# Hand-scheduled two-layer adaLN/FFN kernel: synchronisation of the column-sum evacuation, where VectorE and ScalarE share PSUM banks

A Trainium2 kernel in raw Bass, reviewed for correctness before it was run.

## The reference

~~~python
import numpy as np
import jax
import jax.numpy as jnp
def _softmax(x, axis=-1):
    return jax.nn.softmax(x, axis=axis)
def _gelu(x):
    return jax.nn.gelu(x, approximate=True)
def _silu(x):
    return jax.nn.silu(x)
def _sigmoid(x):
    return jax.nn.sigmoid(x)
def _layernorm(x, axis=-1, eps=1e-05):
    m = jnp.mean(x, axis=axis, keepdims=True)
    v = jnp.var(x, axis=axis, keepdims=True)
    return (x - m) / jnp.sqrt(v + eps)
def _scatter_add(tgt, idx, src, axis=0):
    return tgt.at[idx].add(src)
def _segment_sum(src, seg, n):
    return jax.ops.segment_sum(src, seg, n)
kernel_name = 'mk_adaln_ffn_d2_seqx_r4_dd6d52'
def setup_inputs(seed: int=0):
    np.random.seed(seed)
    _w = jnp.asarray
    def _rec_inputs():
        import jax
        import jax.numpy as jnp
        _rk = jax.random.key(seed)
        x = -0.000125 + 0.9999 * jax.random.normal(jax.random.fold_in(_rk, 1), (128, 64, 1024), jnp.float32)
        _lenS = 64 - jax.random.randint(jax.random.fold_in(_rk, 7), (128,), 0, max(1, 64 // 4) + 1, jnp.int32)
        _lenS2 = 64 - jax.random.randint(jax.random.fold_in(_rk, 8), (128,), 0, max(1, 64 // 4) + 1, jnp.int32)
        cond_128 = 0.0061147 + 1.02565 * jax.random.normal(jax.random.fold_in(_rk, 11), (128, 128), jnp.float32)
        fside_S_0 = -0.022604 + 0.987366 * jax.random.normal(jax.random.fold_in(_rk, 12), (64,), jnp.float32)
        return (x, cond_128, fside_S_0)
    x, cond_128, fside_S_0 = _rec_inputs()
    def _L0_cond_setup():
        import jax, jax.numpy as jnp
        import numpy as np
        K = 8
        T = 1.0
        D_EMBD = 128
        IN_C = 64
        OUT_C = 64
        BS = 32
        H = 1024
        HID = 128
        key = jax.random.key(seed)
        ks = jax.random.split(key, 10)
        s = lambda fan_in: 1.0 / np.sqrt(fan_in)
        return {'x': jax.random.normal(ks[0], (BS, IN_C, H), dtype=jnp.float32), 'embedding': jax.random.normal(ks[1], (BS, D_EMBD), dtype=jnp.float32), 'W0': jax.random.normal(ks[2], (D_EMBD, HID), dtype=jnp.float32) * s(D_EMBD), 'b0': jnp.zeros((HID,), dtype=jnp.float32), 'W1': jax.random.normal(ks[3], (HID, HID), dtype=jnp.float32) * s(HID), 'b1': jnp.zeros((HID,), dtype=jnp.float32), 'W2': jax.random.normal(ks[4], (HID, K), dtype=jnp.float32) * s(HID), 'b2': jnp.zeros((K,), dtype=jnp.float32), 'weight': jax.random.normal(ks[5], (K, OUT_C, IN_C, 1), dtype=jnp.float32) * s(IN_C), 'bias_k': jax.random.normal(ks[6], (K, OUT_C), dtype=jnp.float32) * 0.1}
    _L0_cond_all = _L0_cond_setup()
    _L0_cond_in = {k: v for k, v in _L0_cond_all.items() if k in ('W0', 'b0', 'W1', 'b1', 'W2', 'b2', 'weight', 'bias_k')}
    del _L0_cond_all
    def _L0_ffn_setup():
        import jax, jax.numpy as jnp
        import numpy as np
        D_OUT, D_IN, RANK = (1024, 1024, 128)
        BATCH, SEQ = (4, 512)
        key = jax.random.key(seed)
        kx, ka, kb, kc = jax.random.split(key, 4)
        x = jax.random.normal(kx, (BATCH, SEQ, D_IN), dtype=jnp.float32)
        A = jax.random.normal(ka, (D_OUT, RANK), dtype=jnp.float32) * (1.0 / np.sqrt(RANK))
        B = jax.random.normal(kb, (D_IN, RANK), dtype=jnp.float32) * (1.0 / np.sqrt(D_IN))
        bias = jax.random.normal(kc, (D_OUT,), dtype=jnp.float32)
        return {'x': x, 'A': A, 'B': B, 'bias': bias}
    _L0_ffn_all = _L0_ffn_setup()
    _L0_ffn_in = {k: v for k, v in _L0_ffn_all.items() if k in ('A', 'B', 'bias')}
    del _L0_ffn_all
    def _L1_cond_setup():
        import jax, jax.numpy as jnp
        import numpy as np
        from jax import lax
        N, C_IN, L = (32, 64, 1024)
        C_OUT, K, GROUPS = (64, 9, 4)
        C_DIM, PAD, STRIDE = (128, 4, 1)
        key = jax.random.key(seed)
        k1, k2, k3, k4, k5 = jax.random.split(key, 5)
        x = jax.random.normal(k1, (N, C_IN, L), dtype=jnp.float32)
        c = jax.random.normal(k2, (N, C_DIM), dtype=jnp.float32)
        weight = jax.random.normal(k3, (C_OUT, C_IN // GROUPS, K), dtype=jnp.float32)
        c_weight = jax.random.normal(k4, (C_OUT, C_DIM), dtype=jnp.float32)
        bias = jax.random.normal(k5, (C_OUT,), dtype=jnp.float32)
        return {'x': x, 'c': c, 'weight': weight, 'c_weight': c_weight, 'bias': bias}
    _L1_cond_all = _L1_cond_setup()
    _L1_cond_in = {k: v for k, v in _L1_cond_all.items() if k in ('weight', 'c_weight')}
    del _L1_cond_all
    def _L1_ffn_setup():
        import jax, jax.numpy as jnp
        import numpy as np
        NUM_EXPERTS = 4
        HIDDEN = 1024
        RANK = 8
        ALPHA = 8.0
        SCALE = ALPHA / RANK
        key = jax.random.key(seed)
        ks = jax.random.split(key, 6)
        B, T, H, E, R = (4, 1024, HIDDEN, NUM_EXPERTS, RANK)
        x = jax.random.normal(ks[0], (B, T, H), dtype=jnp.float32)
        W_up = jax.random.normal(ks[1], (H, H), dtype=jnp.float32) / np.sqrt(H)
        gate_w = jax.random.normal(ks[2], (E, H), dtype=jnp.float32) / np.sqrt(H)
        expert_bias = jnp.zeros((E,), dtype=jnp.float32)
        lora_A = jax.random.normal(ks[3], (E, R, H), dtype=jnp.float32) / np.sqrt(H)
        lora_B = jax.random.normal(ks[4], (E, H, R), dtype=jnp.float32) * 0.01
        return {'x': x, 'W_up': W_up, 'gate_w': gate_w, 'expert_bias': expert_bias, 'lora_A': lora_A, 'lora_B': lora_B}
    _L1_ffn_all = _L1_ffn_setup()
    _L1_ffn_in = {k: v for k, v in _L1_ffn_all.items() if k in ('W_up', 'gate_w', 'expert_bias', 'lora_A', 'lora_B')}
    del _L1_ffn_all
    return {'x': x, 'cond_128': cond_128, 'fside_S_0': fside_S_0, 'L0_cond_W0': _L0_cond_in['W0'], 'L0_cond_b0': _L0_cond_in['b0'], 'L0_cond_W1': _L0_cond_in['W1'], 'L0_cond_b1': _L0_cond_in['b1'], 'L0_cond_W2': _L0_cond_in['W2'], 'L0_cond_b2': _L0_cond_in['b2'], 'L0_cond_weight': _L0_cond_in['weight'], 'L0_cond_bias_k': _L0_cond_in['bias_k'], 'L0_ffn_A': _L0_ffn_in['A'], 'L0_ffn_B': _L0_ffn_in['B'], 'L0_ffn_bias': _L0_ffn_in['bias'], 'L1_cond_weight': _L1_cond_in['weight'], 'L1_cond_c_weight': _L1_cond_in['c_weight'], 'L1_ffn_W_up': _L1_ffn_in['W_up'], 'L1_ffn_gate_w': _L1_ffn_in['gate_w'], 'L1_ffn_expert_bias': _L1_ffn_in['expert_bias'], 'L1_ffn_lora_A': _L1_ffn_in['lora_A'], 'L1_ffn_lora_B': _L1_ffn_in['lora_B']}
def reference(x, cond_128, fside_S_0, L0_cond_W0, L0_cond_b0, L0_cond_W1, L0_cond_b1, L0_cond_W2, L0_cond_b2, L0_cond_weight, L0_cond_bias_k, L0_ffn_A, L0_ffn_B, L0_ffn_bias, L1_cond_weight, L1_cond_c_weight, L1_ffn_W_up, L1_ffn_gate_w, L1_ffn_expert_bias, L1_ffn_lora_A, L1_ffn_lora_B):
    import jax
    import jax.numpy as jnp
    def _L0_cond_ref(x, embedding, W0, b0, W1, b1, W2, b2, weight, bias_k):
        import jax, jax.numpy as jnp
        import numpy as np
        K = 8
        T = 1.0
        D_EMBD = 128
        IN_C = 64
        OUT_C = 64
        BS = 32
        H = 1024
        HID = 128
        h = jax.nn.gelu(embedding @ W0 + b0, approximate=False)
        h = jax.nn.gelu(h @ W1 + b1, approximate=False)
        att = jax.nn.softmax((h @ W2 + b2) / T, axis=-1)
        agg_w = jnp.einsum('bk,koi->boi', att, weight[..., 0])
        agg_b = att @ bias_k
        out = jnp.einsum('boi,bih->boh', agg_w, x) + agg_b[:, :, None]
        return out
    def _L0_ffn_ref(x, A, B, bias):
        import jax, jax.numpy as jnp
        import numpy as np
        D_OUT, D_IN, RANK = (1024, 1024, 128)
        BATCH, SEQ = (4, 512)
        weight = A @ B.T
        out = jnp.einsum('bsd,od->bso', x, weight) + bias
        return out
    def _L1_cond_ref(x, c, weight, c_weight, bias):
        import jax, jax.numpy as jnp
        import numpy as np
        from jax import lax
        N, C_IN, L = (32, 64, 1024)
        C_OUT, K, GROUPS = (64, 9, 4)
        C_DIM, PAD, STRIDE = (128, 4, 1)
        out = lax.conv_general_dilated(x, weight, window_strides=(STRIDE,), padding=[(PAD, PAD)], dimension_numbers=('NCH', 'OIH', 'NCH'), feature_group_count=GROUPS)
        ctx = jnp.einsum('nd,od->no', c, c_weight)
        out = out + ctx[:, :, None] + bias[None, :, None]
        return out
    def _L1_ffn_ref(x, W_up, gate_w, expert_bias, lora_A, lora_B):
        import jax, jax.numpy as jnp
        import numpy as np
        NUM_EXPERTS = 4
        HIDDEN = 1024
        RANK = 8
        ALPHA = 8.0
        SCALE = ALPHA / RANK
        B, T, H = x.shape
        E = gate_w.shape[0]
        x_flat = x.reshape(-1, H)
        logits = x_flat @ gate_w.T + expert_bias
        top1 = jnp.argmax(logits, axis=-1)
        one_hot = jax.nn.one_hot(top1, E, dtype=x_flat.dtype)
        base_out = jnp.einsum('bth,oh->bto', x, W_up)
        z = jnp.einsum('nh,erh->ner', x_flat, lora_A)
        d = jnp.einsum('ner,ehr->neh', z, lora_B) * SCALE
        delta = jnp.einsum('neh,ne->nh', d, one_hot)
        return base_out + delta.reshape(B, T, H)
    x = x + _L0_ffn_ref(_L0_cond_ref(x, cond_128, L0_cond_W0, L0_cond_b0, L0_cond_W1, L0_cond_b1, L0_cond_W2, L0_cond_b2, L0_cond_weight, L0_cond_bias_k), L0_ffn_A, L0_ffn_B, L0_ffn_bias)
    x = x + _L1_ffn_ref(_L1_cond_ref(x, cond_128, L1_cond_weight, L1_cond_c_weight, fside_S_0), L1_ffn_W_up, L1_ffn_gate_w, L1_ffn_expert_bias, L1_ffn_lora_A, L1_ffn_lora_B)
    return x
_drawn_inputs = setup_inputs
def setup_inputs(seed=0):
    import zlib
    import numpy as np
    out = dict(_drawn_inputs(seed))
    spreads = {'L0_cond_b0': (0.0, 0.8),
     'L0_cond_b1': (0.0, 0.55),
     'L0_cond_b2': (0.0, 0.526),
     'L1_ffn_expert_bias': (0.0, 0.8)}
    factors = {'L0_cond_bias_k': 2.669}
    for name, (base, spread) in spreads.items():
        noise = np.random.default_rng([zlib.crc32(name.encode()), seed]).standard_normal(out[name].shape)
        drawn = base * np.exp(spread * noise) if base else spread * noise
        out[name] = jnp.asarray(drawn.astype(out[name].dtype))
    for name, factor in factors.items():
        out[name] = (out[name] * factor).astype(out[name].dtype)
    return out
~~~

## The kernel before

This version failed with a data race:

~~~text
PsumBankConflict: PSUM bank conflict (core 0): Activation READ(O0) and the earlier DVE READ(O0) both use PSUM bank 0, partitions 96-127, and nothing orders them: the earlier instruction is DVE instruction #56 and engine Activation is only synchronized with DVE instructions through #53. Two engines may not access one 2048-byte PSUM bank within the same 32-partition quadrant at the same time, reads included and whether or not their bytes overlap (here partitions 0-127 on DVE and 96-98 on Activation): the bank is one single-ported RAM per partition and the hardware does not arbitrate. On trn2 the NEFF runs to completion and NRT reports TRAINIUM_NC_ERROR_TYPE_PSUM_COLLISION (NRT_EXEC_COMPLETED_WITH_ERR, code 1004), a colliding read can return corrupted data and a colliding Activation or DVE write is mostly dropped; measured for every pairing of a PE write, an Activation read or write and a DVE read or write in one block, clean across quadrants and across banks. Order the two with a semaphore wait, or put them on different banks. (neuron-cc's scheduler fences such pairs, in a pass concourse does not run; Tile serializes the accesses to each PSUM bank.)
Prior Instruction I-2306 : DVE TensorCopy wait:S[p_ws]>=1 out=[dt.float32@gsB_70_set:[[36, 128], [1, 36]]] in=[dt.float32@O0_set:[[512, 128], [1, 36]]]  update:S[v_ws]++1
[cut]
~~~

~~~python
import concourse.bass as bass
from concourse import mybir
from contextlib import ExitStack
NB = 128
C = 64
L = 1024
RK = 128
E = 4
R = 8
NG = 4
NS = 32
NT = 64
WC = 36 + L
CH = [(0, 292), (548, 512), (292, 256)]
OFF = [36, 0, 0]
SL = [(0, 2), (4, 8), (2, 4)]
XR = 6
YR = 4
def adaln_ffn(nc, xT, xP, mlp, wkx, bkx, Bd, Ad, biasP, ccT, fsX, Td, Wd, Ld, ebias, out):
    fp32 = mybir.dt.float32
    f32r = mybir.dt.float32r
    ALU = mybir.AluOpType
    ACT = mybir.ActivationFunctionType
    AX = mybir.AxisListType
    agbD = nc.dram_tensor("agb_scratch", (NB, C), fp32, kind="Internal").ap()
    ctx = ExitStack()
    with ctx:
        place = {"": (nc.sbuf_base + 31) // 32 * 32}
        def sb(name, shape, dt=fp32):
            size = 4
            for n in shape[1:]:
                size *= n
            place[name] = place[""]
            place[""] += (size + 31) // 32 * 32
            assert place[""] <= nc.sbuf_usable_end, (name, place[""], nc.sbuf_usable_end)
            return nc.alloc_sbuf_tensor_at(name, shape, dt, offset=place[name])
        def over(name, base, shape, start=0, dt=fp32):
            return nc.alloc_sbuf_tensor_at(name, shape, dt, offset=place[base] + 4 * start)
        Wh = sb("Wh", [128, 8, WC], f32r)
        Wl = sb("Wl", [128, 8, WC], f32r)
        Wr = over("Wr", "Wl", [128, 8, WC])
        Ah = sb("Ah", [128, 8, 128], f32r)
        Al = sb("Al", [128, 8, 128], f32r)
        Ar = over("Ar", "Al", [128, 8, 128])
        Bh = sb("Bh", [128, 8, RK], f32r)
        Bl = sb("Bl", [128, 8, RK], f32r)
        Br = over("Br", "Bl", [128, 8, RK])
        Th = sb("Th", [128, NG, 2, 128], f32r)
        Tl = sb("Tl", [128, NG, 2, 128], f32r)
        Tr = over("Tr", "Tl", [128, NG, 2, 128])
        Ls = sb("Ls", [99, L], f32r)
        biasb = sb("biasb", [128, 8, 129])
        ident = sb("ident", [128, 128])
        onesr = sb("onesr", [128, 128], f32r)
        aggT = sb("aggT", [128, NT, C])
        agg = sb("agg", [128, 2, 128])
        cbn = sb("cbn", [128, NS, 2])
        cb3 = sb("cb3", [128, NT, 3])
        lgb = sb("lgb", [128, NT, E])
        gsB = sb("gsB", [128, 36])
        csB = sb("csB", [128, 1])
        fsB = sb("fsB", [128, 2])
        ebb = sb("ebb", [128, E])
        wts = sb("wts", [128, E])
        low = sb("low", [128, 2])
        xTh = sb("xTh", [128, 8, 256], f32r)
        xTl = sb("xTl", [128, 8, 256], f32r)
        xTr = over("xTr", "xTl", [128, 8, 256])
        u = sb("u", [128, 256])
        agb = sb("agb", [128, 256])
        v = sb("v", [128, 256])
        vh = sb("vh", [128, 2, 2, 4, 16], f32r)
        vl = sb("vl", [128, 2, 2, 4, 16], f32r)
        x1 = sb("x1", [128, XR, 8, 129])
        Xlo = sb("Xlo", [128, NG, 4, 129], f32r)
        Xhi = sb("Xhi", [128, NG, 4, 129], f32r)
        yh = sb("yh", [128, YR, 8, 128], f32r)
        yl = sb("yl", [128, YR, 8, 128], f32r)
        yr = over("yr", "yl", [128, YR, 8, 128])
        osb = sb("osb", [128, 8, 128])
        zl = sb("zl", [128, E * R])
        lg = sb("lg", [128, E])
        mx = sb("mx", [128, 1])
        sc = sb("sc", [128, E])
        m2 = sb("m2", [128, 1])
        zm = sb("zm", [128, E * R])
        zs = sb("zs", [128, 99])
        zst = sb("zst", [99, 128], f32r)
        O = [ctx.enter_context(nc.psum_tensor(f"O{i}", [128, 512], fp32)) for i in range(3)]
        F = [ctx.enter_context(nc.psum_tensor(f"F{i}", [128, 512], fp32)) for i in range(5)]
        small = over("small", "Xhi", [128, 1024])
        pack = small[:, 0:402]
        condT = pack[:, 0:128]
        W0s = pack[:, 128:256]
        W1s = pack[:, 256:384]
        W2s = pack[:, 384:392]
        b2s = pack[:, 392:400]
        b0s = pack[:, 400:401]
        b1s = pack[:, 401:402]
        h1 = small[:, 416:544]
        h2 = small[:, 544:672]
        att = small[:, 672:680]
        atn = small[:, 680:688]
        nmx = small[:, 688:689]
        ssum = small[:, 689:690]
        rs = small[:, 690:691]
        ccs = small[:, 704:768]
        agbs = small[:, 768:832]
        Bsum = small[:, 832:960]
        ats = over("ats", "Xhi", [128, 24], 1024)
        atsT = over("atsT", "Xhi", [24, 128], 1056, f32r)
        bkr = over("bkr", "Xhi", [24, C], 1184)
        bks = over("bks", "Xhi", [24, C], 1184, f32r)
        bkh = over("bkh", "Xhi", [24, C], 1248, f32r)
        wkr = over("wkr", "yl", [24, C * C + C])
        wks = over("wks", "yl", [24, C * C + C], 0, f32r)
        wkh = over("wkh", "yh", [24, C * C], 0, f32r)
        ccX = over("ccX", "osb", [128, 2, 4, 2, 4, 16], C)
        Lr = over("Lr", "x1", [96, L], 5 * 8 * 129)
        def sem(name):
            return ctx.enter_context(nc.semaphore(name))
        g_con, g_wk, g_bk, g_cc, g_txl, g_xb, g_t = (sem(n) for n in ("g_con", "g_wk", "g_bk", "g_cc", "g_txl", "g_xb", "g_t"))
        d_mlp, d_wk, d_bk, d_b, d_a, d_bi, d_cc, d_fs, d_t, d_l, d_eb = (
            sem(n) for n in ("d_mlp", "d_wk", "d_bk", "d_b", "d_a", "d_bi", "d_cc", "d_fs", "d_t", "d_l", "d_eb"))
        d_w = [sem(f"d_w{k}") for k in range(8)]
        d_z, d_agw, d_ag, d_st = (sem(n) for n in ("d_z", "d_agw", "d_ag", "d_st"))
        d_x = [sem(f"d_x{j}") for j in range(XR)]
        d_rx = [sem(f"d_rx{q}") for q in range(2)]
        p_mlp, p_ag, p_agb, p_b, p_cb, p_ws = (sem(n) for n in ("p_mlp", "p_ag", "p_agb", "p_b", "p_cb", "p_ws"))
        p_u, p_tu, p_v, p_o, p_c, p_cc, p_zt, p_dl = (sem(n) for n in ("p_u", "p_tu", "p_v", "p_o", "p_c", "p_cc", "p_zt", "p_dl"))
        a_mlp, a_b, a_ag, a_bd, a_a, a_t, a_l, a_w, a_ws = (sem(n) for n in ("a_mlp", "a_b", "a_ag", "a_bd", "a_a", "a_t", "a_l", "a_w", "a_ws"))
        a_txh, a_u, a_tu, a_vh, a_xs, a_yh, a_zt = (sem(n) for n in ("a_txh", "a_u", "a_tu", "a_vh", "a_xs", "a_yh", "a_zt"))
        v_mlp, v_wk, v_bk, v_ag, v_agb, v_bs, v_b, v_cs, v_a, v_cb, v_l, v_w, v_ws = (
            sem(n) for n in ("v_mlp", "v_wk", "v_bk", "v_ag", "v_agb", "v_bs", "v_b", "v_cs", "v_a", "v_cb", "v_l", "v_w", "v_ws"))
        v_v, v_vl, v_x1, v_xs, v_ty, v_yl, v_z, v_f = (sem(n) for n in ("v_v", "v_vl", "v_x1", "v_xs", "v_ty", "v_yl", "v_z", "v_f"))
        AGB = (O[0], O[1], O[2], F[0], F[1], F[2])
        def x1_half(s, i):
            o = x1[:, (2 * s + i // 2) % XR]
            return o[:, 0:4, 1:129] if i % 2 == 0 else o[:, 4:8, 0:128]
        block = ctx.enter_context(nc.Block())
        @block.sync
        def _(sp):
            def load_xT(s):
                if s >= NS:
                    return
                if s > 0:
                    sp.wait_ge(p_u, s)
                sp.dma_start(xTr[:, :, :], xT[s]).then_inc(d_z, 16)
            def load_x(t):
                if t >= NT:
                    return
                if t >= XR:
                    sp.wait_ge(v_f, 3 * (t - XR) + 3)
                sp.dma_start(x1[:, t % XR], xP[t]).then_inc(d_x[t % XR], 16)
            def load_agb(s):
                if s >= NS:
                    return
                if s == 0:
                    sp.wait_ge(d_agw, 16)
                else:
                    sp.wait_ge(v_v, s)
                src = agbD[4 * s:4 * s + 4, :].rearrange("(a b) o -> a (b o)", a=1).broadcast_to([128, 256])
                sp.dma_start(agb[:, :], src).then_inc(d_ag, 16)
            def rx(s, q):
                if s >= NS:
                    return
                if s > 0:
                    sp.wait_ge(p_c, 4 * (s - 1) + 2 * q + 2)
                sp.wait_ge(v_x1, 4 * s + 2 * q + 2)
                for g in range(2):
                    for b in range(4):
                        p0 = 64 * g + 16 * b
                        sp.dma_start(Xlo[:, 2 * q + g, b, :].bitcast(fp32), x1[p0:p0 + 16, (2 * s + q) % XR, :, :]).then_inc(d_rx[q], 16)
            def store(t):
                sp.wait_ge(v_f, 3 * t + 3)
                sp.dma_start(out[t], osb[:, :, :]).then_inc(d_st, 16)
            sp.dma_start(pack, mlp).then_inc(d_mlp, 16)
            sp.dma_start(wkr[:, 0:C * C], wkx).then_inc(d_wk, 16)
            sp.dma_start(bkr[:, :], bkx).then_inc(d_bk, 16)
            sp.dma_start(Br[:, :, :], Bd).then_inc(d_b, 16)
            load_xT(0)
            sp.dma_start(ccs, ccT).then_inc(d_cc, 16)
            sp.dma_start(fsB[:, :], fsX).then_inc(d_fs, 16)
            sp.dma_start(ebb[:, :], ebias.rearrange("(a n) -> a n", a=1).broadcast_to([128, E])).then_inc(d_eb, 16)
            sp.dma_start(Ar[:, :, :], Ad).then_inc(d_a, 16)
            load_x(0)
            sp.dma_start(biasb[:, :, :], biasP.rearrange("(o a) n -> o a n", o=1).broadcast_to([128, 8, 129])).then_inc(d_bi, 16)
            load_x(1)
            sp.dma_start(Tr[:, :, :, :], Td).then_inc(d_t, 16)
            for k in range(4):
                sp.dma_start(Wr[:, k, :], Wd[:, k, :]).then_inc(d_w[k], 16)
            sp.wait_ge(v_agb, 1)
            sp.dma_start(agbD.rearrange("(t p) o -> p t o", p=2), agbs).then_inc(d_agw, 16)
            load_agb(0)
            for k in range(4, 8):
                sp.dma_start(Wr[:, k, :], Wd[:, k, :]).then_inc(d_w[k], 16)
            sp.dma_start(Lr[:, :], Ld).then_inc(d_l, 16)
            load_xT(1)
            load_x(2)
            load_x(3)
            load_agb(1)
            rx(0, 0)
            rx(0, 1)
            load_x(4)
            sp.wait_ge(v_l, 1)
            load_x(5)
            load_xT(2)
            load_agb(2)
            rx(1, 0)
            rx(1, 1)
            for it in range(NS):
                load_xT(it + 3)
                load_agb(it + 3)
                rx(it + 2, 0)
                store(2 * it)
                load_x(2 * it + 6)
                rx(it + 2, 1)
                store(2 * it + 1)
                load_x(2 * it + 7)
            sp.wait_ge(d_st, 16 * NT)
            sp.wait_ge(d_agw, 16)
        @block.gpsimd
        def _(pool):
            def txl(s):
                if s >= NS:
                    return
                pool.wait_ge(a_txh, s + 1)
                pool.tensor_tensor(xTl[:, :, :], xTr[:, :, :], xTh[:, :, :].bitcast(fp32), ALU.subtract).then_inc(g_txl, 1)
            def xb(t):
                if t >= NT:
                    return
                pool.wait_ge(d_x[t % XR], 16 * (t // XR + 1))
                if t == 0:
                    pool.wait_ge(d_bi, 16)
                pool.tensor_tensor(x1[:, t % XR], x1[:, t % XR], biasb[:, :, :], ALU.add).then_inc(g_xb, 1)
            pool.memset(ident[:, :], 0.0).then_inc(g_con, 1)
            pool.memset(low[:, :], 1.0).then_inc(g_con, 1)
            pool.wait_ge(g_con, 1)
            pool.affine_select(out=ident[:, :], in_=ident[:, :], compare_op=ALU.not_equal,
                               fill=1.0, base=0, pattern=[[-1, 128]], channel_multiplier=1).then_inc(g_con, 1)
            pool.wait_ge(g_con, 2)
            pool.affine_select(out=low[:, 0:1], in_=low[:, 0:1], compare_op=ALU.is_ge, fill=0.0, base=-16,
                               pattern=[[0, 1]], channel_multiplier=1).then_inc(g_con, 1)
            pool.affine_select(out=low[:, 1:2], in_=low[:, 1:2], compare_op=ALU.is_ge, fill=0.0, base=-98,
                               pattern=[[0, 1]], channel_multiplier=1).then_inc(g_con, 1)
            pool.memset(agg[:, :, :], 0.0).then_inc(g_con, 1)
            for h in range(2):
                part = slice(2048 * h, 2048 * h + 2048)
                pool.wait_ge(d_wk, 16)
                pool.tensor_copy(wkh[:, part], wkr[:, part]).then_inc(g_wk, 1)
            pool.wait_ge(d_bk, 16)
            pool.tensor_copy(bkh[:, :], bkr[:, :]).then_inc(g_bk, 1)
            pool.memset(onesr[:, :].bitcast(fp32), 1.0).then_inc(g_con, 1)
            for i in range(E):
                pool.memset(wts[:, i:i + 1], float(E - i)).then_inc(g_con, 1)
            pool.memset(ccX[:, :, :, :, :, :], 0.0).then_inc(g_cc, 1)
            txl(0)
            pool.wait_ge(d_cc, 16)
            pool.wait_ge(g_cc, 1)
            for b in range(4):
                pool.tensor_copy(ccX[:, :, b, :, b, :], ccs.rearrange("p (q g n) -> p q g n", q=2, g=2)).then_inc(g_cc, 1)
            xb(0)
            xb(1)
            pool.wait_ge(a_t, 1)
            pool.tensor_tensor(Tl[:, :, :, :], Tr[:, :, :, :], Th[:, :, :, :].bitcast(fp32), ALU.subtract).then_inc(g_t, 1)
            txl(1)
            xb(2)
            xb(3)
            xb(4)
            txl(2)
            for it in range(NS):
                xb(2 * it + 5)
                txl(it + 3)
                xb(2 * it + 6)
        @block.scalar
        def _(act):
            def copy(dst, src):
                return act.activation(dst, src, ACT.Copy)
            def txh(s):
                if s >= NS:
                    return
                act.wait_ge(d_z, 16 * (s + 1))
                copy(xTh[:, :, :], xTr[:, :, :]).then_inc(a_txh, 1)
            def ut(s):
                if s >= NS:
                    return
                act.wait_ge(p_u, s + 1)
                copy(u[:, :], F[4][:, 0:256]).then_inc(a_u, 1)
            def tuu(s):
                if s >= NS:
                    return
                act.wait_ge(p_tu, s + 1)
                copy(u[:, :], F[4][:, 0:256]).then_inc(a_tu, 1)
            def vhi(s):
                if s >= NS:
                    return
                act.wait_ge(v_v, s + 1)
                copy(vh[:, :, :, :, :].rearrange("p q g b n -> p b (q g) n"),
                     v[:, :].rearrange("p (b g n) -> p b g n", b=4, g=4)).then_inc(a_vh, 1)
            def bd(s):
                if s >= NS:
                    return
                if s == 0:
                    act.wait_ge(v_ag, 16)
                    act.wait_ge(a_ag, 17)
                    act.wait_ge(g_con, 6)
                else:
                    act.wait_ge(p_v, s)
                for b in range(2):
                    part = slice(64 * b, 64 * b + 64)
                    copy(agg[part, :, part], aggT[part, 2 * s:2 * s + 2, :]).then_inc(a_bd, 1)
            def xs(s, q):
                if s >= NS:
                    return
                act.wait_ge(d_rx[q], 128 * (s + 1))
                copy(Xhi[:, 2 * q:2 * q + 2], Xlo[:, 2 * q:2 * q + 2].bitcast(fp32)).then_inc(a_xs, 1)
            def ys(s, q):
                if s >= NS:
                    return
                t = 2 * s + q
                act.wait_ge(v_ty, 4 * s + 2 * q + 2)
                copy(yh[:, t % YR], yr[:, t % YR]).then_inc(a_yh, 1)
            def zt(t):
                act.wait_ge(p_zt, t + 1)
                copy(zst[:, :], O[2][0:99, 0:128]).then_inc(a_zt, 1)
            def agc(c):
                act.wait_ge(p_ag, c + 1)
                src = AGB[c % 6][64:128, :].rearrange("p (o h t) -> p o h t", o=4, h=2)[:, :, 1]
                n_ = 4 if c < 15 else 3
                copy(aggT[64:128, :, 4 * c + 1:4 * c + 1 + n_].rearrange("p t o -> p o t"), src[:, 0:n_]).then_inc(a_ag, 1)
                if c == 15:
                    copy(aggT[64:128, :, 0:1].rearrange("p t o -> p o t"), src[:, 3:4]).then_inc(a_ag, 1)
            def w(k):
                act.wait_ge(d_w[k], 16)
                copy(Wh[:, k, :], Wr[:, k, :]).then_inc(a_w, 1)
            act.wait_ge(p_mlp, 1)
            act.activation(h1, F[4][:, 0:128], ACT.Gelu, bias=b0s).then_inc(a_mlp, 1)
            act.wait_ge(p_mlp, 2)
            act.activation(h2, F[4][:, 128:256], ACT.Gelu, bias=b1s).then_inc(a_mlp, 1)
            act.wait_ge(v_mlp, 2)
            act.activation(atn, att, ACT.Exp, bias=nmx, accum_out=ssum).then_inc(a_mlp, 1)
            act.wait_ge(d_b, 16)
            copy(Bh[:, :, :], Br[:, :, :]).then_inc(a_b, 1)
            txh(0)
            for c in range(16):
                agc(c)
            bd(0)
            act.wait_ge(d_a, 16)
            copy(Ah[:, :, :], Ar[:, :, :]).then_inc(a_a, 1)
            ut(0)
            tuu(0)
            act.wait_ge(d_t, 16)
            copy(Th[:, :, :, :], Tr[:, :, :, :]).then_inc(a_t, 1)
            vhi(0)
            bd(1)
            w(0)
            w(1)
            w(2)
            w(3)
            w(4)
            w(5)
            txh(1)
            w(6)
            act.wait_ge(p_cb, 2)
            act.wait_ge(v_bs, 1)
            act.wait_ge(d_agw, 16)
            xs(0, 0)
            w(7)
            xs(0, 1)
            act.wait_ge(d_l, 16)
            copy(Ls[0:96, :], Lr[:, :]).then_inc(a_l, 1)
            for c in range(3):
                act.wait_ge(p_ws, c + 1)
                copy(Ls[96:99, 128 * SL[c][0]:128 * SL[c][1]], O[c][96:99, OFF[c]:CH[c][1]]).then_inc(a_ws, 1)
            ys(0, 0)
            ys(0, 1)
            ut(1)
            tuu(1)
            vhi(1)
            bd(2)
            txh(2)
            xs(1, 0)
            for it in range(NS):
                xs(it + 1, 1)
                ut(it + 2)
                tuu(it + 2)
                vhi(it + 2)
                bd(it + 3)
                zt(2 * it)
                txh(it + 3)
                ys(it + 1, 0)
                ys(it + 1, 1)
                xs(it + 2, 0)
                zt(2 * it + 1)
        @block.vector
        def _(dve):
            def vv(s):
                if s >= NS:
                    return
                dve.wait_ge(p_v, s + 1)
                dve.wait_ge(d_ag, 16 * (s + 1))
                if s == 0:
                    dve.wait_ge(v_cs, 1)
                else:
                    dve.wait_ge(v_vl, s)
                dve.scalar_tensor_tensor(out=v[:, :], in0=agb[:, :], scalar=csB[:, 0:1], in1=F[4][:, 0:256],
                                         op0=ALU.mult, op1=ALU.add).then_inc(v_v, 1)
            def vlo(s):
                if s >= NS:
                    return
                dve.wait_ge(a_vh, s + 1)
                dve.tensor_tensor(vl[:, :, :, :, :].rearrange("p q g b n -> p b (q g) n"),
                                  v[:, :].rearrange("p (b g n) -> p b g n", b=4, g=4),
                                  vh[:, :, :, :, :].bitcast(fp32).rearrange("p q g b n -> p b (q g) n"),
                                  ALU.subtract).then_inc(v_vl, 1)
            def addx(s, i):
                if s >= NS:
                    return
                if i % 2 == 0:
                    dve.wait_ge(g_xb, 2 * s + i // 2 + 1)
                dve.wait_ge(p_o, 4 * s + i + 1)
                dst = x1_half(s, i)
                dve.tensor_tensor(dst, F[i][:, :].rearrange("p (c a) -> p c a", c=4), dst, ALU.add).then_inc(v_x1, 1)
            def xs(s, q):
                if s >= NS:
                    return
                part = slice(2 * q, 2 * q + 2)
                dve.wait_ge(a_xs, 2 * s + q + 1)
                dve.tensor_tensor(Xlo[:, part], Xlo[:, part].bitcast(fp32), Xhi[:, part].bitcast(fp32), ALU.subtract).then_inc(v_xs, 1)
            def ty(s, g):
                if s >= NS:
                    return
                t = 2 * s + g // 2
                if g % 2 == 0 and t >= YR:
                    dve.wait_ge(p_cc, 3 * (t - YR) + 3)
                dve.wait_ge(p_c, 4 * s + g + 1)
                dve.transpose(yr[:, t % YR].rearrange("p (k r) (g b n) -> p g b k r n", r=2, g=2, b=4)[:, g % 2],
                              F[g][:, :].rearrange("p (b i) -> p b i", i=32)).then_inc(v_ty, 1)
            def ys(s, q):
                if s >= NS:
                    return
                t = 2 * s + q
                dve.wait_ge(a_yh, t + 1)
                dve.tensor_tensor(yl[:, t % YR], yr[:, t % YR], yh[:, t % YR].bitcast(fp32), ALU.subtract).then_inc(v_yl, 1)
            def zc(t):
                zz = zs[:, 0:96].rearrange("p (t n) -> p t n", t=3)
                dve.wait_ge(p_cc, 3 * t + 1)
                dve.tensor_tensor(lg[:, :], O[0][:, 0:4], lgb[:, t, :], ALU.add).then_inc(v_z, 1)
                dve.scalar_tensor_tensor(out=zl[:, :], in0=gsB[:, 4:36], scalar=cbn[:, t // 2, t % 2:t % 2 + 1], in1=O[0][:, 4:36],
                                         op0=ALU.mult, op1=ALU.add)
                dve.wait_ge(v_z, 7 * t + 1)
                dve.reduce_max(mx[:, :], lg[:, :], AX.X).then_inc(v_z, 1)
                if t > 0:
                    dve.wait_ge(p_zt, t)
                dve.tensor_copy(zs[:, 96:99].bitcast(f32r), cb3[:, t, :])
                dve.wait_ge(v_z, 7 * t + 2)
                dve.scalar_tensor_tensor(out=sc[:, :], in0=lg[:, :], scalar=mx[:, 0:1], in1=wts[:, :],
                                         op0=ALU.is_equal, op1=ALU.mult).then_inc(v_z, 1)
                dve.wait_ge(v_z, 7 * t + 3)
                dve.reduce_max(m2[:, :], sc[:, :], AX.X).then_inc(v_z, 1)
                dve.wait_ge(v_z, 7 * t + 4)
                dve.scalar_tensor_tensor(out=zm[:, :].rearrange("p (e r) -> p e r", e=E),
                                         in0=sc[:, :].unsqueeze(2).broadcast_to([128, E, R]), scalar=m2[:, 0:1],
                                         in1=zl[:, :].rearrange("p (e r) -> p e r", e=E),
                                         op0=ALU.is_equal, op1=ALU.mult).then_inc(v_z, 1)
                dve.wait_ge(v_z, 7 * t + 5)
                dve.tensor_copy(zz[:, 0::2, :].bitcast(f32r), zm[:, :].unsqueeze(1).broadcast_to([128, 2, 32])).then_inc(v_z, 1)
                dve.wait_ge(v_z, 7 * t + 6)
                dve.tensor_tensor(zz[:, 1, :].bitcast(f32r), zm[:, :], zz[:, 0, :], ALU.subtract).then_inc(v_z, 1)
            def f(t, c):
                lo, hi = SL[c]
                xs_ = x1[:, t % XR, lo:hi, 1:129] if c != 1 else x1[:, t % XR, lo:hi, 0:128]
                if c == 0 and t > 0:
                    dve.wait_ge(d_st, 16 * t)
                dve.wait_ge(p_dl, 3 * t + c + 1)
                dve.tensor_tensor(osb[:, lo:hi, :], O[c][:, OFF[c]:CH[c][1]].rearrange("p (c a) -> p c a", c=hi - lo), xs_,
                                  ALU.add).then_inc(v_f, 1)
            def wks_(h):
                part = slice(2048 * h, 2048 * h + 2048)
                dve.wait_ge(g_wk, h + 1)
                dve.scalar_tensor_tensor(out=wks[:, part], in0=wkr[:, part], scalar=low[0:24, 0:1], in1=wkh[:, part].bitcast(fp32),
                                         op0=ALU.mult, op1=ALU.subtract).then_inc(v_wk, 1)
            def agc(c):
                dve.wait_ge(p_ag, c + 1)
                dve.tensor_copy(aggT[0:64, :, 4 * c:4 * c + 4].rearrange("p t o -> p o t"),
                                AGB[c % 6][0:64, :].rearrange("p (o h t) -> p o h t", o=4, h=2)[:, :, 0]).then_inc(v_ag, 1)
            def w(k):
                dve.wait_ge(a_w, k + 1)
                dve.tensor_tensor(Wl[:, k, :], Wr[:, k, :], Wh[:, k, :].bitcast(fp32), ALU.subtract).then_inc(v_w, 1)
            wks_(0)
            dve.wait_ge(p_mlp, 3)
            dve.tensor_tensor(att, F[4][:, 384:392], b2s, ALU.add).then_inc(v_mlp, 1)
            dve.wait_ge(v_mlp, 1)
            dve.tensor_reduce(nmx, att, AX.X, ALU.max, negate=True).then_inc(v_mlp, 1)
            dve.wait_ge(a_mlp, 3)
            dve.reciprocal(rs, ssum).then_inc(v_mlp, 1)
            dve.wait_ge(v_mlp, 3)
            dve.tensor_scalar(att, atn, rs, None, ALU.mult).then_inc(v_mlp, 1)
            dve.wait_ge(v_mlp, 4)
            dve.tensor_copy(ats[:, 16:24].bitcast(f32r), att).then_inc(v_mlp, 1)
            dve.wait_ge(v_mlp, 5)
            dve.tensor_tensor(ats[:, 8:16].bitcast(f32r), ats[:, 16:24], att, ALU.subtract).then_inc(v_mlp, 1)
            dve.wait_ge(v_mlp, 6)
            dve.tensor_scalar(ats[:, 0:8].bitcast(f32r), ats[:, 16:24], -1.0, None, ALU.mult).then_inc(v_mlp, 1)
            dve.wait_ge(p_mlp, 4)
            dve.tensor_copy(atsT[:, :], O[0][0:24, 0:128]).then_inc(v_mlp, 1)
            wks_(1)
            dve.wait_ge(v_wk, 1)
            dve.tensor_copy(wks[:, C * C:C * C + C], wks[:, 0:C]).then_inc(v_wk, 1)
            dve.wait_ge(g_bk, 1)
            dve.scalar_tensor_tensor(out=bks[:, :], in0=bkr[:, :], scalar=low[0:24, 0:1], in1=bkh[:, :].bitcast(fp32),
                                     op0=ALU.mult, op1=ALU.subtract).then_inc(v_bk, 1)
            dve.wait_ge(d_b, 16)
            for c in range(4):
                agc(c)
            dve.tensor_reduce(Bsum, Br[:, :, :].rearrange("p c k -> p k c"), AX.X, ALU.add).then_inc(v_bs, 1)
            for c in range(4, 8):
                agc(c)
            dve.wait_ge(a_b, 1)
            dve.wait_ge(v_bs, 1)
            dve.tensor_tensor(Bl[:, :, :], Br[:, :, :], Bh[:, :, :].bitcast(fp32), ALU.subtract).then_inc(v_b, 1)
            for c in range(8, 16):
                agc(c)
            dve.wait_ge(p_agb, 1)
            dve.tensor_copy(agbs, F[4][:, 256:320]).then_inc(v_agb, 1)
            dve.wait_ge(p_b, 1)
            dve.tensor_copy(csB[:, :], F[3][:, 64:65]).then_inc(v_cs, 1)
            dve.wait_ge(a_a, 1)
            dve.tensor_tensor(Al[:, :, :], Ar[:, :, :], Ah[:, :, :].bitcast(fp32), ALU.subtract).then_inc(v_a, 1)
            dve.wait_ge(d_fs, 16)
            dve.wait_ge(p_cb, 2)
            for q in range(2):
                dve.tensor_scalar(cbn[:, :, q], F[3][:, 32 * q:32 * q + 32], fsB[:, q:q + 1], None, ALU.add).then_inc(v_cb, 1)
            cbf = cbn[:, :, :].rearrange("p s q -> p (s q)")
            dve.wait_ge(v_cb, 2)
            dve.tensor_copy(cb3[:, :, 2].bitcast(f32r), cbf).then_inc(v_cb, 1)
            vv(0)
            dve.wait_ge(v_cb, 3)
            dve.tensor_tensor(cb3[:, :, 1].bitcast(f32r), cb3[:, :, 2], cbf, ALU.subtract).then_inc(v_cb, 1)
            dve.tensor_scalar(cb3[:, :, 0].bitcast(f32r), cb3[:, :, 2], -1.0, None, ALU.mult).then_inc(v_cb, 1)
            vlo(0)
            for i in range(4):
                addx(0, i)
            for k in range(6):
                w(k)
            xs(0, 0)
            w(6)
            w(7)
            xs(0, 1)
            dve.wait_ge(a_l, 1)
            dve.tensor_tensor(Ls[64:96, :], Lr[64:96, :], Ls[64:96, :].bitcast(fp32), ALU.subtract).then_inc(v_l, 1)
            dve.wait_ge(p_ws, 1)
            dve.tensor_copy(gsB[:, :], O[0][:, 0:36]).then_inc(v_ws, 1)
            for c in range(3):
                lo, hi = 128 * SL[c][0], 128 * SL[c][1]
                dve.wait_ge(a_ws, c + 1)
                dve.scalar_tensor_tensor(out=Ls[96:99, lo:hi], in0=O[c][96:99, OFF[c]:CH[c][1]], scalar=low[96:99, 1:2],
                                         in1=Ls[96:99, lo:hi].bitcast(fp32), op0=ALU.mult, op1=ALU.subtract).then_inc(v_ws, 1)
            ty(0, 0)
            ty(0, 1)
            ys(0, 0)
            ty(0, 2)
            ty(0, 3)
            ys(0, 1)
            vv(1)
            vlo(1)
            dve.wait_ge(d_eb, 16)
            for e in range(E):
                dve.tensor_scalar(lgb[:, :, e], cbf, gsB[:, e:e + 1], ebb[:, e:e + 1], ALU.mult, ALU.add).then_inc(v_ws, 1)
            for i in range(4):
                addx(1, i)
            xs(1, 0)
            dve.wait_ge(v_ws, 8)
            dve.wait_ge(v_cb, 5)
            for it in range(NS):
                t = 2 * it
                xs(it + 1, 1)
                zc(t)
                vv(it + 2)
                vlo(it + 2)
                addx(it + 2, 0)
                addx(it + 2, 1)
                f(t, 0)
                addx(it + 2, 2)
                addx(it + 2, 3)
                f(t, 1)
                ty(it + 1, 0)
                ty(it + 1, 1)
                f(t, 2)
                ys(it + 1, 0)
                ty(it + 1, 2)
                ty(it + 1, 3)
                zc(t + 1)
                ys(it + 1, 1)
                xs(it + 2, 0)
                f(t + 1, 0)
                f(t + 1, 1)
                f(t + 1, 2)
        @block.tensor
        def _(pe):
            def unit_u(s):
                if s >= NS:
                    return
                pe.wait_ge(g_txl, s + 1)
                if s == 0:
                    pe.wait_ge(v_b, 1)
                    pe.wait_ge(v_agb, 1)
                else:
                    pe.wait_ge(v_v, s)
                for c in range(8):
                    pe.matmul(F[4][:, 0:256], Bh[:, c, :], xTh[:, c, :], start=c == 0, stop=False)
                    pe.matmul(F[4][:, 0:256], Bh[:, c, :], xTl[:, c, :], start=False, stop=False)
                    last = pe.matmul(F[4][:, 0:256], Bl[:, c, :], xTh[:, c, :], start=False, stop=c == 7)
                last.then_inc(p_u, 1)
            def unit_tu(s):
                if s >= NS:
                    return
                pe.wait_ge(a_u, s + 1)
                pe.transpose(F[4][:, 0:128], u[:, 0:128], ident[:, :])
                pe.transpose(F[4][:, 128:256], u[:, 128:256], ident[:, :]).then_inc(p_tu, 1)
            def unit_v(s):
                if s >= NS:
                    return
                pe.wait_ge(a_tu, s + 1)
                pe.wait_ge(a_bd, 2 * s + 2)
                pe.matmul(F[4][:, 0:128], u[:, 0:128], agg[:, 0, :], start=True, stop=True)
                pe.matmul(F[4][:, 128:256], u[:, 128:256], agg[:, 1, :], start=True, stop=True).then_inc(p_v, 1)
            def unit_o(s, i):
                if s >= NS:
                    return
                q, h = i // 2, i % 2
                if i == 0:
                    pe.wait_ge(v_vl, s + 1)
                if s == 0 and i == 0:
                    pe.wait_ge(v_a, 1)
                if s == 0 and i == 3:
                    pe.wait_ge(v_cb, 2)
                    pe.wait_ge(v_cs, 1)
                if s == 1:
                    pe.wait_ge(v_ty, i + 1)
                if s > 1:
                    pe.wait_ge(v_ty, 4 * (s - 2) + i + 1)
                for n_, (w, m) in enumerate(((vh, Ah), (vh, Al), (vl, Ah))):
                    last = pe.matmul(F[i][:, :], w[:, q].rearrange("p g b n -> p (g b n)"),
                                     m[:, 4 * h:4 * h + 4, :].rearrange("p c a -> p (c a)"), start=n_ == 0, stop=n_ == 2)
                last.then_inc(p_o, 1)
            def unit_c(s, g):
                if s >= NS:
                    return
                if g % 2 == 0:
                    pe.wait_ge(v_xs, 2 * s + g // 2 + 1)
                if s == 0 and g == 0:
                    pe.wait_ge(g_t, 1)
                if s == 0:
                    pe.wait_ge(v_x1, g + 1)
                elif s + 1 < NS:
                    pe.wait_ge(v_x1, 4 * (s + 1) + g + 1)
                else:
                    pe.wait_ge(v_ty, 4 * (s - 1) + g + 1)
                for blk in range(2):
                    for n_, (w, m) in enumerate(((Th, Xhi), (Tl, Xhi), (Th, Xlo))):
                        last = pe.matmul(F[g][:, :], w[:, g, blk, :], m[:, g, :, blk:blk + 128],
                                         start=blk == 0 and n_ == 0, stop=blk == 1 and n_ == 2)
                last.then_inc(p_c, 1)
            def step_c(t, c, k):
                c0, w_ = CH[c]
                if c == 0 and k == 0:
                    pe.wait_ge(v_yl, t + 1)
                if t == 0 and k == 0:
                    pe.wait_ge(v_ws, c + 2)
                if t > 0 and k == 0:
                    pe.wait_ge(v_f, 3 * (t - 1) + c + 1)
                if c == 2 and k == 0:
                    pe.wait_ge(a_zt, t + 1)
                for n_, (w, m) in enumerate(((yh, Wh), (yh, Wl), (yl, Wh))):
                    last = pe.matmul(O[c][:, 0:w_], w[:, t % YR, k, :], m[:, k, c0:c0 + w_],
                                     start=k == 0 and n_ == 0, stop=k == 7 and n_ == 2)
                if k == 7:
                    last.then_inc(p_cc, 1)
            def unit_zt(t):
                pe.wait_ge(v_z, 7 * t + 7)
                if t > 0:
                    pe.wait_ge(v_f, 3 * t)
                else:
                    pe.wait_ge(v_ws, 4)
                pe.transpose(O[2][0:99, 0:128], zs[:, :], ident[:, :]).then_inc(p_zt, 1)
            def unit_dl(t, c):
                if c == 0:
                    pe.wait_ge(a_zt, t + 1)
                if t == 0 and c == 0:
                    pe.wait_ge(v_l, 1)
                    pe.wait_ge(v_ws, 4)
                pe.matmul(O[c][:, OFF[c]:CH[c][1]], zst[:, :], Ls[:, 128 * SL[c][0]:128 * SL[c][1]], start=False, stop=True,
                          skip_group_check=True).then_inc(p_dl, 1)
            def agg_(c):
                if c == 0:
                    pe.wait_ge(v_wk, 1)
                    pe.wait_ge(v_mlp, 8)
                if c == 7:
                    pe.wait_ge(v_wk, 2)
                if c == 15:
                    pe.wait_ge(v_wk, 3)
                if c >= 6:
                    pe.wait_ge(v_ag, c - 5)
                    pe.wait_ge(a_ag, c - 5)
                for j in range(4):
                    o = 4 * c + j
                    last = pe.matmul(AGB[c % 6][:, 128 * j:128 * j + 128],
                                     wks[:, 64 * o:64 * o + 128], atsT[:, :], start=True, stop=True)
                last.then_inc(p_ag, 1)
            def wsum(c):
                c0, w_ = CH[c]
                for k in range(8):
                    if c == 0:
                        pe.wait_ge(v_w, k + 1)
                    pe.matmul(O[c][:, 0:w_], onesr[:, :], Wh[:, k, c0:c0 + w_], start=k == 0, stop=False)
                    last = pe.matmul(O[c][:, 0:w_], onesr[:, :], Wl[:, k, c0:c0 + w_], start=False, stop=k == 7)
                last.then_inc(p_ws, 1)
            pe.wait_ge(d_mlp, 16)
            pe.matmul(F[4][:, 0:128], W0s, condT, start=True, stop=True).then_inc(p_mlp, 1)
            pe.wait_ge(a_mlp, 1)
            pe.matmul(F[4][:, 128:256], W1s, h1, start=True, stop=True).then_inc(p_mlp, 1)
            pe.wait_ge(a_mlp, 2)
            pe.matmul(F[4][:, 384:392], h2, W2s, start=True, stop=True).then_inc(p_mlp, 1)
            pe.wait_ge(g_con, 3)
            pe.wait_ge(v_mlp, 7)
            pe.transpose(O[0][0:24, 0:128], ats[:, :], ident[:, :]).then_inc(p_mlp, 1)
            for c in range(8):
                agg_(c)
            pe.wait_ge(v_bk, 1)
            pe.matmul(F[4][:, 256:320], atsT[:, :], bks[:, :], start=True, stop=True).then_inc(p_agb, 1)
            for c in range(8, 16):
                agg_(c)
            pe.wait_ge(v_bs, 1)
            pe.wait_ge(g_con, 7)
            pe.matmul(F[3][:, 64:65], Bsum, onesr[:, 0:1].bitcast(fp32), start=True, stop=True).then_inc(p_b, 1)
            unit_u(0)
            unit_tu(0)
            pe.wait_ge(g_cc, 5)
            pe.wait_ge(v_cs, 1)
            for q in range(2):
                for b in range(4):
                    b0_ = 64 * (b % 2) + b // 2
                    last = pe.matmul(F[3][:, 32 * q:32 * q + 32], ccX[:, q, b].rearrange("p g b n -> p (g b n)"),
                                     condT[:, b0_:b0_ + 63:2], start=b == 0, stop=b == 3)
                last.then_inc(p_cb, 1)
            unit_v(0)
            pe.wait_ge(v_ag, 16)
            pe.wait_ge(a_ag, 17)
            for i in range(4):
                unit_o(0, i)
            wsum(0)
            wsum(1)
            wsum(2)
            for g in range(4):
                unit_c(0, g)
            unit_u(1)
            unit_tu(1)
            unit_v(1)
            for i in range(4):
                unit_o(1, i)
            for it in range(NS):
                for n in range(48):
                    t = 2 * it + n // 24
                    step_c(t, n % 24 // 8, n % 8)
                    if n == 3:
                        unit_u(it + 2)
                    if n == 7:
                        unit_tu(it + 2)
                    if n == 9:
                        unit_v(it + 2)
                    if n % 24 == 12:
                        unit_zt(t)
                    if n % 24 == 14:
                        unit_dl(t, 0)
                    if n % 24 == 15:
                        unit_dl(t, 1)
                    if n % 24 == 23:
                        unit_dl(t, 2)
                    if n in (13, 14, 15, 16):
                        unit_o(it + 2, n - 13)
                    if n in (18, 21, 26, 30):
                        unit_c(it + 1, {18: 0, 21: 1, 26: 2, 30: 3}[n])
_INS = ['x', 'cond_128', 'fside_S_0', 'L0_cond_W0', 'L0_cond_b0', 'L0_cond_W1', 'L0_cond_b1', 'L0_cond_W2', 'L0_cond_b2',
        'L0_cond_weight', 'L0_cond_bias_k', 'L0_ffn_A', 'L0_ffn_B', 'L0_ffn_bias', 'L1_cond_weight', 'L1_cond_c_weight',
        'L1_ffn_W_up', 'L1_ffn_gate_w', 'L1_ffn_expert_bias', 'L1_ffn_lora_A', 'L1_ffn_lora_B']
def laid_out(np, x, cond, fside, W0, b0, W1, b1, W2, b2, wk, bias_k, A, B, fbias, cw, ccw, Wup, gate, ebias, loA, loB):
    pos = np.array([[8 * a + (r + 4) % 8 for a in range(128)] for r in range(8)])
    row = np.array([[8 * (32 * (k // 2) + p % 32) + 2 * (p // 32) + k % 2 for k in range(8)] for p in range(128)])
    xT = x.reshape(NS, 256, 8, 128).transpose(0, 3, 2, 1)
    xt = x.reshape(NS, 4, 2, 2, 16, L).transpose(0, 2, 3, 1, 4, 5).reshape(NT, 128, L)[:, :, pos]
    xP = np.zeros((NT, 128, 8, 129), np.float32)
    xP[:, :, 0:4, 1:129] = xt[:, :, 0:4]
    xP[:, :, 4:8, 0:128] = xt[:, :, 4:8]
    biasP = np.zeros((8, 129), np.float32)
    biasP[0:4, 1:129] = fbias[pos[0:4]]
    biasP[4:8, 0:128] = fbias[pos[4:8]]
    condT = cond.reshape(NT, 2, 128).transpose(2, 1, 0).reshape(128, 128)
    mlp = np.concatenate([condT, W0, W1, W2, np.broadcast_to(b2[None, :], (128, 8)), b0[:, None], b1[:, None]], axis=1)
    wkx = np.concatenate([wk.reshape(8, C * C)] * 3, axis=0)
    bkx = np.concatenate([bias_k] * 3, axis=0)
    Bd = B.reshape(8, 128, RK).transpose(1, 0, 2)
    Ad = A[pos].transpose(2, 0, 1)
    fsX = np.broadcast_to(fside.reshape(2, 2, 1, 16), (2, 2, 4, 16)).reshape(2, 128).T
    Td = np.zeros((16, 8, NG, 2, 8, 16), np.float32)
    for r in range(8):
        for o in range(8):
            for blk in range(2):
                k = 8 * blk + r - o
                if 0 <= k <= 8:
                    Td[:, r, :, blk, o, :] = cw[:, :, k].reshape(NG, 16, 16).transpose(2, 0, 1)
    Td = Td.reshape(128, NG, 2, 128)
    cols = np.concatenate([gate, loA.reshape(E * R, L), Wup[pos.reshape(-1)]], axis=0)
    Wd = cols.T[row]
    Ld = loB[:, pos.reshape(-1), :].transpose(0, 2, 1).reshape(E * R, L)
    Ld = np.concatenate([Ld, Ld, Ld], axis=0)
    return dict(xT=xT, xP=xP, mlp=mlp, wkx=wkx, bkx=bkx, Bd=Bd, Ad=Ad, biasP=biasP, ccT=ccw.T, fsX=fsX, Td=Td, Wd=Wd, Ld=Ld, ebias=ebias)
def kernel(**inputs):
    import numpy as _np
    import concourse.bacc as _bacc
    from concourse import mybir as _mybir
    from concourse.bass_utils import run_bass_kernel_spmd as _run
    nc = _bacc.Bacc("TRN2", target_bir_lowering=False, num_devices=1, dynamic_dma_scratch_size=1024)
    arrays, args = {}, []
    for name, a in laid_out(_np, *[_np.asarray(inputs[n]) for n in _INS]).items():
        a = _np.ascontiguousarray(a)
        arrays[f"in_{name}_dram"] = a
        args.append(nc.dram_tensor(f"in_{name}_dram", a.shape, _mybir.dt.from_np(a.dtype), kind="ExternalInput").ap())
    o = nc.dram_tensor("out_0_dram", (NT, 128, 8, 128), _mybir.dt.float32, kind="ExternalOutput").ap()
    adaln_ffn(nc, *args, o)
    r = _run(nc, [arrays], core_ids=[0])
    o = _np.asarray(r.results[0]["out_0_dram"]).reshape(NS, 2, 2, 4, 16, 8, 128)
    o = o.transpose(0, 3, 1, 2, 4, 6, 5)
    return _np.ascontiguousarray(_np.concatenate([o[..., 4:8], o[..., 0:4]], axis=-1)).reshape(NB, C, L)
~~~

## The change

The kernel streams 64 tiles through a conditional channel mix, a low-rank FFN, a grouped convolution as block-Toeplitz matmuls, and an up-projection with top-1 LoRA experts, using hi/lo float32r splits for accuracy. Before the main loop, TensorE sums the columns of the up-projection, gate and LoRA-A weights, so that the convolution's constant context bias can be applied after the projection. The edit makes VectorE take the gate and LoRA-A sums from bank `O[0]` only once ScalarE has finished its own copy out of that bank.

~~~diff
--- before.py
+++ after.py
@@ -548,9 +548,9 @@
             w(7)
             xs(0, 1)
             dve.wait_ge(a_l, 1)
             dve.tensor_tensor(Ls[64:96, :], Lr[64:96, :], Ls[64:96, :].bitcast(fp32), ALU.subtract).then_inc(v_l, 1)
-            dve.wait_ge(p_ws, 1)
+            dve.wait_ge(a_ws, 1)
             dve.tensor_copy(gsB[:, :], O[0][:, 0:36]).then_inc(v_ws, 1)
             for c in range(3):
                 lo, hi = 128 * SL[c][0], 128 * SL[c][1]
                 dve.wait_ge(a_ws, c + 1)
~~~

## The check

The check is the build for the chip, then a run in the instruction-level simulator with its race detector on. The run must end, and the outputs must be finite and agree with the reference within bounds. The ways it can end:

A. it passes
B. a data race: two accesses to the same memory (SBUF, PSUM or DRAM) that nothing orders, a PSUM bank conflict among them
C. a semaphore race: a wait that different increments can meet, or an increment or clear that is not ordered with a wait and can change what the wait sees
D. deadlock or hang: instructions wait on each other for ever, whether the build finds the cycle, the simulator stops, or the run times out
E. NaN or inf turns up in an output or on the way
F. wrong values: finite, but they differ from the reference by more than the check allows
G. a read of memory that was never written or still holds another tile's data, or an access out of bounds
H. the build refuses the kernel: no space, an operand or instruction that the hardware rules do not allow, or a check of the builder such as low-precision accumulation
I. the chip stops the program with an error

## The review, before the run

**Changed area: banks O[0..2] around `wsum`.**
- PE writes `O[c]` and increments `p_ws`.
- ScalarE waits `p_ws` c+1, reads `O[c][96:99]` and increments `a_ws`.
- VectorE now waits `a_ws` 1 before `gsB <- O[0][:, 0:36]`. The PE write is ordered through ScalarE's own wait on `p_ws`.
- While VectorE reads `O[0]`, ScalarE can only be on `O[1]` or `O[2]`. The later VectorE reads of `O[c]` wait `a_ws` c+1. No bank has two readers.
- The next PE write to `O[0]` and `O[1]` is `step_c(0,c,0)`, behind `pe.wait_ge(v_ws, c + 2)`. `v_ws` is 1 after gsB and c+2 after the read of `O[c]`, so the counts match. `unit_zt(0)` waits `v_ws` 4.

**Could the new wait deadlock?** ScalarE's copies need `p_ws`. PE's `wsum` needs `v_w` up to 8, and VectorE issues those before the new wait. `a_l` also comes earlier on ScalarE. There is no cycle.

**gsB read by `lgb` with no direct wait on `v_ws`.** VectorE's `ys(0,0)` waits `a_yh` 1. ScalarE raises that after `v_ty` 2, which comes from an instruction later than gsB. The read is ordered. `zc` starts after `v_ws` 8 = 1+3+4 and `v_cb` 5.

**Main loop, never reached by the earlier run.**
- O[0]: `zc(t)` reads after `p_cc` 3t+1. `unit_dl(t,0)` waits `a_zt`, which follows `p_zt`, which follows `v_z` 7t+7. `step_c(t+1,0,0)` waits `v_f` 3t+1. Safe.
- O[2]: the transpose waits `v_f` 3t, ScalarE reads after `p_zt`, and `step_c(t,2,0)` waits `a_zt` t+1. It then starts a fresh group, so the later `start=False` LoRA matmul accumulates onto set bits.
- F[0..3]: `unit_o(s)` waits `v_ty` 4(s-2)+i+1. For s=2 the previous content is `unit_o(1)`, not a convolution. `v_vl` 3 covers this, because `vlo(2)` follows `addx(1,*)` on VectorE. `unit_c(s)` waits `v_x1` 4(s+1)+g+1. At s=31 it switches to `v_ty` 4·30+g+1, which is right.
- F[4]: the chain u, `a_u`, transpose, `a_tu`, v, `v_v` is closed on every trip.
- yr/yl/yh with four slots: `p_cc` 3(t-4)+3 protects reuse, and ScalarE inherits it through `v_ty`.
- x1 with six slots: `load_x(t)` waits `v_f` 3(t-6)+3. Slot 5, shared with `Lr`, waits `v_l`.
- osb: `d_st` 16t allows one store in flight. `d_rx[q]` counts 8·16=128 per trip, and the next batch is issued after `p_c`.
- zc scratch: seven `v_z` increments per tile match 7t+1 to 7t+7. The unincremented `zl` write precedes the fourth.

**Liveness through one trip.** PE at n=12 needs `zc(t)`; n=13 needs `vlo(it+2)`; n=14 needs ScalarE `zt(2it)`, placed after `vhi` and `bd`, both already satisfiable. n=18 needs `addx(it+2,0)`, and n=36 needs `f(t,2)` and `zc(t+1)`. VectorE's order meets each of these. `rx(it+2,0)` needs only `p_c` at n=21 and `v_x1`. The last trips return early on every engine consistently.

**Overlays.** `ccX` spills 64 floats past osb and ends exactly at m2; its readers finish before `p_cb`. `wks` spills 64 floats into osb, and `ccX` starts at that offset.

**Numerics and layout.** The signs of the rows (−hi, −hi, lo) against cb3 (−hi, −lo, hi) give all three products. SL, CH and OFF tile the 1060 columns. Tap k = 8·blk+r−o matches Td. The 32×32 block transpose matches `row`. Ties go to the first expert through `wts`.

**Least trusted:** the unrun steady state, mainly the s=2 reuse of F[0..3] that leans on `v_vl`, and possible top-1 flips from rounding.

A 0.82, B 0.07, C 0.02, D 0.02, E 0.01, F 0.04, G 0.01, H 0.01, I 0.00

Forecast: A

## The result

The version passed the check. It also gave the right result on a Trainium2 chip.

## Why

**The reported conflict is closed.** In the version before, VectorE's `gsB` copy waited only `p_ws` 1, the same event ScalarE waits for. Both could then read `O[0]` at once, and both touch the quadrant of partitions 96-127.

The Trainium skill's "PSUM — Partial Sum Buffer" counts two reads from different engines in one bank and quadrant as a collision, even at disjoint columns. Now `dve.wait_ge(a_ws, 1)` starts the copy only after ScalarE's first `Ls[96:99, ...]` copy has completed. The PE write is still ordered, because ScalarE itself waited `act.wait_ge(p_ws, c + 1)`.

ScalarE moves on to `O[1]` and `O[2]`. VectorE enters those behind `dve.wait_ge(a_ws, c + 1)`. ScalarE never reads `O[0]` again: in the main loop it reads `O[2]` through `zt` and `F[4]` through `ut` and `tuu`.

**The new wait makes no cycle.** On VectorE, `w(0)` to `w(7)` and the `v_l` step stand before it. On PE, `wsum(0)` needs `v_w` 8, which those supply. On ScalarE, `a_l` stands before the `p_ws` loop. Nothing ScalarE needs up to its first `a_ws` increment comes from VectorE code behind the wait.

**The next write to `O[0]`.** `step_c(0,0,0)` waits `v_ws` 2 and also `v_yl` 1. VectorE raises `v_yl` in `ys(0,0)`, after every read in the column-sum section, so this place is held twice.

**The `AGB` banks.** VectorE and ScalarE both read `AGB[c % 6]` after the same `p_ag`, with no order between them. This is safe because VectorE takes `[0:64, :]` and ScalarE `[64:128, :]`, which share no quadrant. If the two shared a quadrant, the same kind of conflict would come back (not run). In `agg_`, PE reuses a bank only after both `v_ag` and `a_ag` reach `c - 5`.

**`O[c]` across tiles.** `pe.wait_ge(v_f, 3 * (t - 1) + c + 1)` keeps the next tile's fresh group off a bank that `f` is still reading. For `t` = 1, `c` = 0 it waits for `v_f` 1. One less would wait for 0, and PE could overwrite `O[0]` during the read, since no earlier PE wait in that trip covers `f(0,0)` (not run).

**`O[0]` inside a tile.** `zc(t)` reads the logits while the LoRA matmul is still to come. `unit_dl(t, 0)` waits `a_zt`, which follows `p_zt`, which follows `v_z` 7t+7.

**`F[0..3]` at s = 2.** Here the `v_ty` wait is already met and says nothing about `addx(1,*)`. Other waits cover it, among them `v_vl` 3 in `unit_o`, and `v_z` 7 in `unit_zt(0)`, which PE passes one step earlier. On VectorE both `zc(0)` and `vlo(2)` stand after `addx(1,*)`.

**`Xhi` overlay.** Setup data such as `condT`, `Bsum` and `agbs` lie under `Xhi`. ScalarE overwrites it only after `p_cb` 2, `v_bs` 1 and `d_agw` 16, which cover the last users of `condT`, `Bsum` and `agbs`.

**Numerics.** Rows (−hi, −hi, lo) against `cb3` (−hi, −lo, hi) give the three leading products.

**What decides, and what stays open.** The two runs differ in one wait: with `p_ws` the detector reported the conflict, and with `a_ws` the check passes. They do not show which of the doubled waits are needed, what the changed wait costs in time, or how near the outputs come to the bounds.

## On a chip

A simulator pass leaves open how the chip's activation tables round: the Trainium skill's "ScalarE: Activation LUTs" measures `exp` off by up to 165 ULP, and nothing shown says whether the simulator models that. The right result on a Trainium2 chip shows that the rounding did no harm in that run; how it holds with other inputs rests on nothing shown.

## The review in hindsight

The forecast was right. The deciding step was "While VectorE reads `O[0]`, ScalarE can only be on `O[1]` or `O[2]`", together with the trace that found no cycle through the new wait.

Three things were thin. The place named least trusted was said to lean on `v_vl`. It is covered a second time, since `unit_zt(0)` at n=12 waits `v_z` 7, and `zc(0)` follows `addx(1,*)` on VectorE.

The review also left out the `AGB` banks, the other place where VectorE and ScalarE read one bank after the same PE signal. No wait orders those reads; the split at partition 64, a quadrant boundary, keeps them legal. The three waits that free the `Xhi` overlay were left out too.

## What to carry to other kernels

When two engines read one PSUM bank after the same matmul, a wait on that matmul is not enough: one reader must be ordered behind the other, or they must keep to different 32-partition quadrants. Look for every pair of engines that open the same bank with nothing ordering one behind the other, as when both wait on the same producer signal. After moving a wait from the producer to the other reader, check that the producer's order is inherited and that nothing the other reader needs before its signal stands behind the new wait.
